# A change to a kernel

A Trainium2 kernel in raw Bass. Each change is traced through the code before it is run; then its result is given, and at the end why.

## The inputs

From the reference program:

~~~python
kernel_name = 'mk_dlrm_tower_d1_rec_r8_059f27'
~~~

The reference program's inputs, by name, type and shape:

~~~text
dense_ctx: float32 [2048, 16]
ids: int32 [2048, 26]
tbl_0: float32 [12500, 32]
tbl_1: float32 [1000, 32]
tbl_2: float32 [1250, 32]
tbl_3: float32 [1250, 32]
tbl_4: float32 [1250, 32]
tbl_5: float32 [1000, 32]
tbl_6: float32 [12500, 32]
tbl_7: float32 [1250, 32]
tbl_8: float32 [12500, 32]
tbl_9: float32 [1250, 32]
tbl_10: float32 [12500, 32]
tbl_11: float32 [12500, 32]
tbl_12: float32 [12500, 32]
tbl_13: float32 [125000, 32]
tbl_14: float32 [12500, 32]
tbl_15: float32 [125000, 32]
tbl_16: float32 [1000, 32]
tbl_17: float32 [12500, 32]
tbl_18: float32 [125000, 32]
tbl_19: float32 [12500, 32]
tbl_20: float32 [125000, 32]
tbl_21: float32 [1250, 32]
tbl_22: float32 [1250, 32]
tbl_23: float32 [125000, 32]
tbl_24: float32 [1250, 32]
tbl_25: float32 [1250, 32]
W_top1: float32 [272, 512]
b_top1: float32 [512]
W_top2: float32 [512, 256]
b_top2: float32 [256]
W_top3: float32 [256, 1]
L0_rec_W1: float32 [128, 26, 26]
L0_rec_b1: float32 [128]
L0_rec_W2: float32 [128, 128, 26]
L0_rec_b2: float32 [128]
~~~

## The kernel

This version passes the check below. Lines that stand in the diff are not repeated here, as marked.

~~~python
from contextlib import ExitStack
import concourse.bass as bass
from concourse import mybir
F32 = mybir.dt.float32
I32 = mybir.dt.int32
U32 = mybir.dt.uint32
ALU = mybir.AluOpType
ACT = mybir.ActivationFunctionType
P = 128
F = 26
K = 32
Q4 = P // K
NB = 2048
BLK = 2 * P
BLOCKS = NB // BLK
# ... lines 16 to 71 stand in the diff
        def sb(name, shape, dt=F32):
            return ctx.enter_context(nc.sbuf_tensor(name + "_sb", shape, dt))
# ... lines 74 to 89 stand in the diff
        GA = sb("gram_ab", [P, 2, BLK])
        w1_sb = sb("w1", [P, F, F])
        w1s = sb("w1_sym", [P, V1W])
        w2_sb = sb("w2", [P, F, H])
        scale_sb = sb("scale", [P, NS])
# ... lines 95 to 103 stand in the diff
        wt2_sb = sb("w_top2", [P, D1 // P, D2])
        bt2_sb = sb("b_top2", [P, D2 // P])
        wt3_sb = sb("w_top3", [P, D2 // P])
# ... lines 107 to 120 stand in the diff
        s_bk = sem("cin_bias_ready")
# ... lines 122 to 174 stand in the diff
            with pool.Fori(0, BLOCKS) as g:
                for u in range(2):
                    pool.wait_ge(s_et[u], g + FREE)
                    pool.tensor_copy(idx[u][:], idx_all[:, 2 * g + u, :]).then_inc(s_idx[u], 1)
                    pool.wait_ge(s_idx[u], g + 1)
                    pool.nop(nofuse=True)
                    for f in range(F):
                        pool.indirect_dma_start(
                            out=E[u][:, f * K:(f + 1) * K], out_offset=None, in_=tables[f],
                            in_offset=bass.IndirectOffsetOnAxis(ap=idx[u][:, f:f + 1].bitcast(U32), axis=0),
# ... lines 185 to 204 stand in the diff
                for s in range(4 * i, min(4 * i + 4, NS)):
# ... lines 206 to 370 stand in the diff
                dve.tensor_tensor(V[:, 4 * i:4 * i + n, :],
# ... lines 372 to 401 stand in the diff
    from concourse import mybir
    from concourse.bass_utils import run_bass_kernel_spmd as run
    nc = bacc.Bacc("TRN2", target_bir_lowering=False, num_devices=1)
    arrays = {}
    def given(name, a):
        arrays[name] = np.ascontiguousarray(a)
        return nc.dram_tensor(name, arrays[name].shape, mybir.dt.from_np(arrays[name].dtype),
                              kind="ExternalInput").ap()
    args = [
        given("ids", inputs["ids"]),
        [given(f"tbl_{f}", inputs[f"tbl_{f}"]) for f in range(F)],
        given("dense_t", np.asarray(inputs["dense_ctx"]).T),
        given("w1", inputs["L0_rec_W1"]),
        given("w2t", np.asarray(inputs["L0_rec_W2"]).transpose(1, 2, 0)),
        given("b1", np.asarray(inputs["L0_rec_b1"]).reshape(H, 1)),
        given("b2", np.asarray(inputs["L0_rec_b2"]).reshape(H, 1)),
        given("w_top1_in", inputs["W_top1"]),
        given("b_top1_in", np.asarray(inputs["b_top1"]).reshape(D1 // P, P).T),
        given("w_top2_in", inputs["W_top2"]),
        given("b_top2_in", np.asarray(inputs["b_top2"]).reshape(D2 // P, P).T),
        given("w_top3_in", np.asarray(inputs["W_top3"]).reshape(D2 // P, P).T),
        given("weight_scale", weight_scale(np)),
        given("identity", np.eye(P, dtype=np.float32)),
    ]
    out = nc.dram_tensor("y_out", (NB, 1), F32, kind="ExternalOutput").ap()
    dlrm_program(nc, *args, out)
    return run(nc, [arrays], core_ids=[0]).results[0]["y_out"]
~~~

## The check

Each version is built for the chip and then run in the instruction-level simulator with its race detector on. The run must end, and the outputs must be finite and agree with the reference within bounds. A version can fail by a data race, a semaphore race, a deadlock, NaN or inf, wrong values, a read of memory that it has not written, or a refusal by the build. The simulator fills memory that was never written with NaN and refuses most reads of bytes that still belong to an earlier tile. The race detector takes semaphore waits and drains, with what follows from them, as order. Queue order serves between TensorE's matmuls and transposes, except in the row-tile case below; on another engine it does not order a compute instruction's write after an earlier compute instruction's read, whatever the distance. It also counts as data races, when nothing orders them, two engines on one PSUM bank and 32-partition quadrant, reads included; two matmuls from different row tiles of one tiling mode into one bank and quadrant; and two Pool instructions in which different Q7 cores both read or both write the same 16 partitions, the cores being counted from each operand's start partition. A wait on an engine's compute instruction covers its earlier compute instructions. Most reads of SBUF or PSUM bytes last written under another tensor's name are refused, padding included.

## Change 1, to the kernel above

~~~diff
--- before.py
+++ after.py
@@ -16,56 +16,67 @@
 OCT = 4
 H = 128
 D1, D2, DC = 512, 256, 16
-NA, NX = 13, 5
-NY = NA - 2
-J0 = NY
+P1, P2, C2, C1, S1, S2 = 0, 4, 8, 13, 15, 20
+NA = C1
 def triangle(lo, hi):
     return [(l, l + 1, l, hi) for l in range(lo, hi)]
-SEG_A = [(0, NX, NX, NY), (NY, NA, 0, NY), (NY, NY + 1, NY, NA), (NY + 1, NA, NY + 1, NA)]
-SEG_XY = triangle(0, NX) + triangle(NX, NY)
-SEG_B = triangle(NA, F)
 def place(segs, c):
     out = []
     for s in segs:
         out.append((c,) + s)
         c += (s[1] - s[0]) * (s[3] - s[2])
     return out, c
-PA, C_XY = place(SEG_A, F)
-PXY, C_B = place(SEG_XY, C_XY)
-PB, NQ = place(SEG_B, C_B)
-R0 = C_B
-R1 = NQ - C_XY
-N0 = F - J0 + 1
-N1 = F + 1
+SEG_A, C_S = place(triangle(C1, S1) + [(C1, S1, S1, F), (S1, S2, S2, F)], F)
+SEG_S, C_ONE = place(triangle(S1, S2) + triangle(S2, F), C_S)
+SEG_P, C_B = place(triangle(P1, P2) + triangle(P2, C2), C_ONE + 1)
+SEG_B, NQ = place([(P1, P2, P2, C2), (P1, C2, C2, C1)] + triangle(C2, C1), C_B)
+LO0, HI0 = NA, C_B
+LO1, HI1 = C_S, NQ
+R0, R1 = HI0 - LO0, HI1 - LO1
+N0 = 1 + S1
+N1 = F - C2 + 1
+NC = F + 2
 GJ = 9
-S_J0, S_U, S_G0, S_J1 = 0, F - J0, F - J0 + 1, F - J0 + 2
-S_G1, S_AB = S_J1 + F, S_J1 + F + 1
+S_G0 = 0
+S_J0 = 1
+S_J1 = S_J0 + S1
+S_G1 = S_J1 + F - C2
+S_AB = S_G1 + 1
 NS = S_AB + 2
-V1W = F * F + 2
+V1W = NA * F + (F - NA) ** 2 + 1
+assert R0 <= P and R1 <= P and N0 * Q4 * 8 <= 512 and N1 * Q4 * 4 <= 512 and V1W <= 512
 def weight_scale(np):
     pair = {}
-    for c, l0, l1, m0, m1 in PA + PXY + PB:
+    for c, l0, l1, m0, m1 in SEG_A + SEG_S + SEG_P + SEG_B:
         for l in range(l0, l1):
             for m in range(m0, m1):
-                pair[c + (l - l0) * (m1 - m0) + m - m0] = (min(l, m), max(l, m))
+                pair[c + (l - l0) * (m1 - m0) + m - m0] = (l, m)
     w = np.zeros((P, NS), np.float32)
     times = {1: 6, 2: 2, 3: 1}
-    for r in range(F, R0):
-        l, m = pair[r]
-        w[r, S_G0] = 0.5 if l == m else 1.0
-        for j in range(max(J0, m), F):
-            w[r, S_J0 + j - J0] = 1.0 / times[len({l, m, j})]
-    w[:F, S_U] = 1.0
-    for r in range(R1):
-        l, m = pair[C_XY + r]
-        if l >= NA:
-            w[r, S_G1] = 0.5 if l == m else 1.0
-        for j in range(F):
-            own = (j < NA or j >= m) if l >= NA else (j < NY and (j >= m or j < NX <= l))
-            if own:
-                w[r, S_J1 + j] = 1.0 / times[len({l, m, j})]
+    for c, (l, m) in pair.items():
+        once = {j: 1.0 / times[len({l, m, j})] for j in range(F)}
+        if LO0 <= c < HI0:
+            r = c - LO0
+            if l >= NA:
+                w[r, S_G0] = 0.5 if l == m else 1.0
+                js = [j for j in range(S1) if j < NA or j <= l]
+            else:
+                js = [j for j in range(C2) if j >= m or (j < P2 <= l)]
+            for j in js:
+                w[r, S_J0 + j] = once[j]
+        if LO1 <= c < HI1:
+            r = c - LO1
+            if l < NA:
+                w[r, S_G1] = 0.5 if l == m else 1.0
+                js = [j for j in range(C2, F) if j >= m]
+            else:
+                js = [j for j in range(S1, F) if j >= m or (j < S2 <= l)]
+            for j in js:
+                w[r, S_J1 + j - C2] = once[j]
+    w[C_ONE - LO0, S_J0:S_J0 + S1] = 1.0
+    w[C_ONE - LO1, S_J1 + S1 - C2:S_J1 + F - C2] = 1.0
     w[:GJ * NA, S_AB] = 1.0
-    w[:(F - NA - GJ) * NA, S_AB + 1] = 1.0
+    w[:(NA - GJ) * NA, S_AB + 1] = 1.0
     return w
 def dlrm_program(nc, ids, tables, dense_t, w1, w2t, b1, b2, wt1, bt1, wt2, bt2, wt3, scale, ident, out):
     with ExitStack() as ctx:
@@ -74,16 +85,18 @@
         def sem(name):
             return ctx.enter_context(nc.semaphore(name))
         bank = ctx.enter_context(nc.psum_tensor("bank", [P, 8, 512], F32))
-        shared = sb("shared", [P, max(F * V1W, (N0 + N1) * BLK + NS * H)])
+        T_BANK = (0, 1)
+        HALF_BANK = (2, 3)
+        Z_BANK = (7, 6)
+        T_W, V_W = (N0 + N1) * BLK, NS * H
+        shared = sb("shared", [P, max(F * V1W, T_W + V_W)])
         V1 = shared[:, 0:F * V1W].rearrange("p (j x) -> p j x", x=V1W)
-        V1p = V1[:, :, 0:F * F].rearrange("p j (l m) -> p j l m", m=F)
         T0 = shared[:, 0:N0 * BLK].rearrange("p (j b) -> p j b", b=BLK)
-        T1 = shared[:, N0 * BLK:(N0 + N1) * BLK].rearrange("p (j b) -> p j b", b=BLK)
-        V = shared[:, (N0 + N1) * BLK:(N0 + N1) * BLK + NS * H].rearrange("p (s h) -> p s h", h=H)
-        Qb = [sb(f"products{u}", [P, max(NQ * K, NS * P)]) for u in range(2)]
-        Q = [q[:, 0:NQ * K].rearrange("p (c b) -> p c b", b=K) for q in Qb]
-        SP = Qb[1][:, 0:NS * P].rearrange("p (s r) -> p s r", r=P)
-        BD = [sb(f"blockdiag{u}", [P, K, Q4, N1]) for u in range(2)]
+        T1 = shared[:, N0 * BLK:T_W].rearrange("p (j b) -> p j b", b=BLK)
+        V = shared[:, T_W:T_W + V_W].rearrange("p (s h) -> p s h", h=H)
+        Q = [sb(f"products{u}", [P, NQ, K]) for u in range(2)]
+        SP = Q[1][:].rearrange("p c b -> p (c b)")[:, 0:NS * P].rearrange("p (s r) -> p s r", r=P)
+        BD = [sb(f"blockdiag{u}", [P, K, Q4, NC]) for u in range(2)]
         E = [sb(f"embedding{u}", [P, F * K]) for u in range(2)]
         idx_all = sb("idx_all", [P, NB // P, F], I32)
         idx = [sb(f"idx{u}", [P, F], I32) for u in range(2)]
@@ -95,9 +108,7 @@
         ident_sb = sb("ident", [P, P])
         b_sb = sb("cin_bias", [P, 2])
         bk_sb = sb("cin_bias_k", [P, 2])
-        dense_y = sb("dense_and_y", [K + 1, NB])
-        dense_sb = dense_y[0:DC, :]
-        y_sb = dense_y[K:K + 1, :]
+        dense_sb = sb("dense", [DC, NB])
         wt1_sb = sb("w_top1", [P, 2, D1])
         wt1d_sb = sb("w_top1_dense", [DC, D1])
         bt1_sb = sb("b_top1", [P, D1 // P])
@@ -107,14 +118,17 @@
         z_sb = sb("z", [P, 2, BLK])
         h1_sb = sb("h1", [P, D1 // P, BLK])
         h2_sb = sb("h2", [P, D2 // P, BLK])
+        y_sb = sb("y", [1, BLK])
         s_ids = sem("ids_loaded")
-        s_wload = sem("cin_weights_loaded")
+        s_w1load = sem("w1_loaded")
+        s_w2load = [sem(f"w2_loaded{n}") for n in range(2)]
+        s_cload = sem("constants_loaded")
         s_tload = sem("top_weights_loaded")
-        s_zero = sem("zeroed")
+        s_zero = sem("blockdiag_zeroed")
+        s_ones = sem("blockdiag_ones")
         s_w1s = sem("w1_sym_ready")
         s_v1 = sem("v1_products_ready")
-        s_v1a = sem("v1_copied_by_act")
-        s_v1d = sem("v1_copied_by_dve")
+        s_v1c = [sem("v1_copied_by_act"), sem("v1_copied_by_dve")]
         s_add = sem("weight_sums_step")
         s_vt = sem("weights_transposed")
         s_v = sem("weights_scaled")
@@ -122,53 +136,57 @@
         s_idx = [sem(f"tile_indices_copied{u}") for u in range(2)]
         s_emb = [sem(f"embeddings_gathered{u}") for u in range(2)]
         s_et = [sem(f"embeddings_transposed{u}") for u in range(2)]
-        s_q = [sem(f"products_ready{u}") for u in range(2)]
-        s_bd = [sem(f"blockdiag_ready{u}") for u in range(2)]
+        s_q = [sem(f"tile_operands_ready{u}") for u in range(2)]
         s_p0 = sem("octet_rows0_ready")
-        s_p1 = [sem(f"octet_rows1_ready{u}") for u in range(2)]
+        s_p1 = [sem(f"half_rows1_ready{u}") for u in range(2)]
         s_e0 = [sem(f"rows0_copied{r}") for r in range(2)]
-        s_e1 = [sem(f"rows1_copied{r}") for r in range(2)]
+        s_e1 = [sem(f"rows1_copied{k}") for k in range(2)]
         s_gab = sem("gram_ab_moved")
-        s_z = sem("z_ready")
-        s_za = sem("z1_copied_by_act")
-        s_zd = sem("z2_copied_by_dve")
+        s_z2 = sem("z2_ready")
+        s_z1 = sem("z1_ready")
+        s_zc = sem("z_copied")
         s_h1 = sem("h1_ready")
-        s_h1a = sem("h1_copied_by_act")
-        s_h1d = sem("h1_copied_by_dve")
+        s_h1c = sem("h1_copied")
         s_h2 = sem("h2_ready")
-        s_h2a = sem("h2_copied_by_act")
-        s_h2d = sem("h2_copied_by_dve")
+        s_h2c = sem("h2_copied")
         s_y = sem("y_ready")
-        s_yd = sem("y_copied_by_dve")
+        s_yc = sem("y_copied")
         s_out = sem("y_stored")
         FREE = 1
         GATHERED = 16 * F
-        W_LOADS = 16 * 7
-        T_LOADS = 16 * 7
+        HALVES = 2 * OCT
         QUADS = -(-NS // 4)
+        M1, M2 = D1 // P, D2 // P
         block = ctx.enter_context(nc.Block())
         @block.sync
         def _(sp):
-            sp.dma_start(idx_all[:], ids.rearrange("(t p) f -> p t f", p=P)).then_inc(s_ids, 16)
-            for dst, src in ((w1_sb[:], w1), (w2_sb[:], w2t), (scale_sb[:], scale), (ident_sb[:], ident),
-                             (w1s[:, F * F:F * F + 1], b1), (b_sb[:, 0:1], b1), (b_sb[:, 1:2], b2)):
-                sp.dma_start(dst, src).then_inc(s_wload, 16)
-            for dst, src in ((dense_sb, dense_t),
+            sp.dma_start(w1_sb[:], w1).then_inc(s_w1load, 16)
+            sp.dma_start(w1s[:, V1W - 1:V1W], b1).then_inc(s_w1load, 16)
+            sp.dma_start(w2_sb[:, 0:6, :], w2t[:, 0:6, :]).then_inc(s_w2load[0], 16)
+            sp.dma_start(w2_sb[:, 6:F, :], w2t[:, 6:F, :]).then_inc(s_w2load[1], 16)
+            for dst, src in ((scale_sb[:], scale), (ident_sb[:], ident), (b_sb[:, 0:1], b1), (b_sb[:, 1:2], b2)):
+                sp.dma_start(dst, src).then_inc(s_cload, 16)
+            for dst, src in ((dense_sb[:], dense_t),
                              (wt1_sb[:], wt1[0:2 * H].rearrange("(c p) n -> p c n", p=P)),
                              (wt1d_sb[:], wt1[2 * H:2 * H + DC]),
                              (wt2_sb[:], wt2.rearrange("(c p) n -> p c n", p=P)),
                              (bt1_sb[:], bt1), (bt2_sb[:], bt2), (wt3_sb[:], wt3)):
                 sp.dma_start(dst, src).then_inc(s_tload, 16)
-            with sp.Fori(0, BLOCKS) as g:
+            def spread_gram(g):
                 for r in range(2):
                     sp.wait_ge(s_e0[r], OCT * (g + 1) + FREE)
-                sp.wait_ge(s_z, g + FREE)
-                for n in range(F - NA):
-                    r = n % GJ * NA
-                    sp.dma_start(GA[r:r + NA, n // GJ, :], T0[0:NA, NA - J0 + n, :]).then_inc(s_gab, 16)
-            sp.wait_ge(s_yd, BLOCKS)
-            sp.dma_start(out.rearrange("b o -> o b"), y_sb).then_inc(s_out, 16)
-            sp.wait_ge(s_out, 16)
+                for j in range(NA):
+                    r = j % GJ * NA
+                    sp.dma_start(GA[r:r + NA, j // GJ, :], T0[0:NA, 1 + j, :]).then_inc(s_gab, 16)
+            def store(g):
+                sp.wait_ge(s_yc, g + 1)
+                sp.dma_start(out.rearrange("(g b) o -> g o b", b=BLK)[g], y_sb[:]).then_inc(s_out, 16)
+            spread_gram(0)
+            with sp.Fori(1, BLOCKS) as g:
+                spread_gram(g)
+                store(g - 1)
+            store(BLOCKS - 1)
+            sp.wait_ge(s_out, 16 * (BLOCKS + FREE))
         @block.gpsimd
         def _(pool):
             pool.wait_ge(s_ids, 16)
@@ -185,20 +203,18 @@
                         ).then_inc(s_emb[u], 16)
         @block.tensor
         def _(pe):
-            pe.wait_ge(s_wload, W_LOADS)
+            pe.wait_ge(s_w1load, 32)
             pe.wait_ge(s_w1s, 1)
-            half = V1W // 2
             for j in range(F):
-                if j >= 4:
-                    pe.wait_ge((s_v1a, s_v1d)[j % 2], (j - 4) // 2 + 1)
-                b = j % 4 * 2
-                for n in range(2):
-                    mm = pe.matmul(bank[:, b + n, 0:half], w2_sb[:, j, :], w1s[:, n * half:(n + 1) * half],
-                                   start=True, stop=True)
-                mm.then_inc(s_v1, 1)
-            pe.wait_ge(s_v1a, F // 2)
-            pe.wait_ge(s_v1d, F // 2)
+                if j in (0, 6):
+                    pe.wait_ge(s_w2load[j // 6], 16)
+                if j >= 8:
+                    pe.wait_ge(s_v1c[j % 2], (j - 8) // 2 + 1)
+                pe.matmul(bank[:, j % 8, 0:V1W], w2_sb[:, j, :], w1s[:], start=True, stop=True).then_inc(s_v1, 1)
+            for k in range(2):
+                pe.wait_ge(s_v1c[k], F // 2)
             pe.wait_ge(s_add, 4)
+            pe.wait_ge(s_cload, 16 * 4)
             for i in range(QUADS):
                 if i >= 8:
                     pe.wait_ge(s_v, i - 7)
@@ -206,165 +222,220 @@
                     mm = pe.transpose(bank[:, i % 8, s % 4 * H:(s % 4 + 1) * H], SP[:, s, :], ident_sb[:])
                 mm.then_inc(s_vt, 1)
             pe.wait_ge(s_v, QUADS)
-            pe.wait_ge(s_tload, T_LOADS)
-            pe.sem_inc(s_z, FREE)
+            pe.sem_inc(s_z1, FREE)
             for u in range(2):
                 pe.sem_inc(s_p1[u], FREE)
-            with pe.Fori(0, BLOCKS) as g:
-                for u in range(2):
-                    pe.wait_ge(s_q[u], g + 1)
-                    pe.wait_ge(s_bd[u], g + 1)
-                    for o in range(OCT):
-                        r = o % 2
-                        pe.wait_ge(s_e0[r], OCT * g + 2 * u + o // 2 + FREE)
-                        for b in range(8):
-                            mm = pe.matmul(bank[0:R0, r, b * Q4 * N0:(b + 1) * Q4 * N0],
-                                           Q[u][:, 0:R0, 8 * o + b], BD[u][:, 8 * o + b, :, J0:N1],
-                                           start=True, stop=True)
-                        mm.then_inc(s_p0, 1)
-                        pe.wait_ge(s_e1[r], OCT * g + 2 * u + o // 2 + FREE)
-                        for b in range(8):
-                            mm = pe.matmul(bank[0:R1, 2 + 2 * r + b // 4, b % 4 * Q4 * N1:(b % 4 + 1) * Q4 * N1],
-                                           Q[u][:, C_XY:NQ, 8 * o + b], BD[u][:, 8 * o + b, :, :],
-                                           start=True, stop=True)
+            def tile_sums(g, u):
+                pe.wait_ge(s_q[u], g + 1)
+                for o in range(OCT):
+                    r = o % 2
+                    pe.wait_ge(s_e0[r], OCT * g + 2 * u + o // 2 + FREE)
+                    for b in range(8):
+                        mm = pe.matmul(bank[0:R0, T_BANK[r], b * Q4 * N0:(b + 1) * Q4 * N0],
+                                       Q[u][:, LO0:HI0, 8 * o + b], BD[u][:, 8 * o + b, :, 0:N0],
+                                       start=True, stop=True)
+                    mm.then_inc(s_p0, 1)
+                    for k in range(2):
+                        pe.wait_ge(s_e1[k], HALVES * g + OCT * u + o + FREE)
+                        for b in range(4):
+                            mm = pe.matmul(bank[0:R1, HALF_BANK[k], b * Q4 * N1:(b + 1) * Q4 * N1],
+                                           Q[u][:, LO1:HI1, 8 * o + 4 * k + b],
+                                           BD[u][:, 8 * o + 4 * k + b, :, NC - N1:NC], start=True, stop=True)
                         mm.then_inc(s_p1[u], 1)
+            def z_rows0(g):
                 for r in range(2):
                     pe.wait_ge(s_e0[r], OCT * (g + 1) + FREE)
-                    pe.wait_ge(s_e1[r], OCT * (g + 1) + FREE)
-                for s in range(N0):
-                    pe.matmul(bank[:, 6, 0:BLK], V[0:R0, S_J0 + s, :], T0[0:R0, s, :], start=(s == 0), stop=False)
-                for s in range(F):
-                    pe.matmul(bank[:, 6, 0:BLK], V[0:R1, S_J1 + s, :], T1[0:R1, s, :], start=False, stop=(s == F - 1))
-                pe.matmul(bank[:, 7, 0:BLK], V[0:R0, S_G0, :], T0[0:R0, N0 - 1, :], start=True, stop=False)
-                pe.matmul(bank[:, 7, 0:BLK], V[0:R1, S_G1, :], T1[0:R1, N1 - 1, :], start=False, stop=False)
-                pe.wait_ge(s_gab, 16 * (F - NA) * (g + 1))
-                for c, rows in enumerate((GJ * NA, (F - NA - GJ) * NA)):
-                    mm = pe.matmul(bank[:, 7, 0:BLK], V[0:rows, S_AB + c, :], GA[0:rows, c, :],
+                for s in range(1, N0):
+                    pe.matmul(bank[:, Z_BANK[1], 0:BLK], V[0:R0, s, :], T0[0:R0, s, :], start=(s == 1), stop=False)
+            def z_rest(g):
+                for k in range(2):
+                    pe.wait_ge(s_e1[k], HALVES * (g + 1) + FREE)
+                for s in range(N1 - 1):
+                    mm = pe.matmul(bank[:, Z_BANK[1], 0:BLK], V[0:R1, S_J1 + s, :], T1[0:R1, s, :],
+                                   start=False, stop=(s == N1 - 2))
+                mm.then_inc(s_z2, 1)
+                pe.matmul(bank[:, Z_BANK[0], 0:BLK], V[0:R0, S_G0, :], T0[0:R0, 0, :], start=True, stop=False)
+                pe.matmul(bank[:, Z_BANK[0], 0:BLK], V[0:R1, S_G1, :], T1[0:R1, N1 - 1, :], start=False, stop=False)
+                pe.wait_ge(s_gab, 16 * NA * (g + 1))
+                for c, rows in enumerate((GJ * NA, (NA - GJ) * NA)):
+                    mm = pe.matmul(bank[:, Z_BANK[0], 0:BLK], V[0:rows, S_AB + c, :], GA[0:rows, c, :],
                                    start=False, stop=(c == 1))
-                mm.then_inc(s_z, 1)
-                pe.wait_ge(s_za, g + 1)
-                pe.wait_ge(s_zd, g + 1)
-                for c in range(D1 // P):
+                mm.then_inc(s_z1, 1)
+            def top1(g):
+                pe.wait_ge(s_zc, 2 * (g + 1))
+                for c in range(M1):
                     n = slice(c * P, (c + 1) * P)
-                    pe.matmul(bank[:, 2 + c, 0:BLK], wt1d_sb[:, n], dense_sb[:, bass.ds(g * BLK, BLK)],
-                              start=True, stop=False)
-                    pe.matmul(bank[:, 2 + c, 0:BLK], wt1_sb[:, 0, n], z_sb[:, 0, :], start=False, stop=False)
-                    pe.matmul(bank[:, 2 + c, 0:BLK], wt1_sb[:, 1, n], z_sb[:, 1, :],
+                    h = bank[:, Z_BANK[c % 2], 0:BLK]
+                    if c >= 2:
+                        pe.wait_ge(s_h1c, M1 * g + c - 1)
+                    pe.matmul(h, wt1_sb[:, 0, n], z_sb[:, 0, :], start=True, stop=False)
+                    pe.matmul(h, wt1_sb[:, 1, n], z_sb[:, 1, :], start=False, stop=False)
+                    pe.matmul(h, wt1d_sb[:, n], dense_sb[:, bass.ds(g * BLK, BLK)],
                               start=False, stop=True).then_inc(s_h1, 1)
-                pe.wait_ge(s_h1a, 2 * (g + 1))
-                pe.wait_ge(s_h1d, 2 * (g + 1))
-                for c in range(D2 // P):
-                    for k in range(D1 // P):
-                        mm = pe.matmul(bank[:, c, 0:BLK], wt2_sb[:, k, c * P:(c + 1) * P], h1_sb[:, k, :],
-                                       start=(k == 0), stop=(k == D1 // P - 1))
+            def top2(g):
+                pe.wait_ge(s_h1c, M1 * (g + 1))
+                for c in range(M2):
+                    for k in range(M1):
+                        mm = pe.matmul(bank[:, Z_BANK[1 - c], 0:BLK], wt2_sb[:, k, c * P:(c + 1) * P], h1_sb[:, k, :],
+                                       start=(k == 0), stop=(k == M1 - 1))
                     mm.then_inc(s_h2, 1)
-                pe.wait_ge(s_h2a, g + 1)
-                pe.wait_ge(s_h2d, g + 1)
-                for k in range(D2 // P):
-                    mm = pe.matmul(bank[0:1, 6, 0:BLK], wt3_sb[:, k:k + 1], h2_sb[:, k, :],
-                                   start=(k == 0), stop=(k == D2 // P - 1))
+            def top3(g):
+                pe.wait_ge(s_h2c, M2 * (g + 1))
+                for k in range(M2):
+                    mm = pe.matmul(bank[0:1, Z_BANK[0], 0:BLK], wt3_sb[:, k:k + 1], h2_sb[:, k, :],
+                                   start=(k == 0), stop=(k == M2 - 1))
                 mm.then_inc(s_y, 1)
+            tile_sums(0, 0)
+            tile_sums(0, 1)
+            z_rows0(0)
+            z_rest(0)
+            pe.wait_ge(s_tload, 16 * 7)
+            with pe.Fori(1, BLOCKS) as g:
+                tile_sums(g, 0)
+                top1(g - 1)
+                tile_sums(g, 1)
+                top2(g - 1)
+                pe.wait_ge(s_h2c, M2 * (g - 1) + 1)
+                z_rows0(g)
+                top3(g - 1)
+                pe.wait_ge(s_yc, g)
+                z_rest(g)
+            top1(BLOCKS - 1)
+            top2(BLOCKS - 1)
+            top3(BLOCKS - 1)
         @block.scalar
         def _(act):
+            act.dma_start(idx_all[:], ids.rearrange("(t p) f -> p t f", p=P)).then_inc(s_ids, 16)
+            for u in range(2):
+                ins = act.memzero(BD[u][:])
+            ins.then_inc(s_zero, 1)
             for j in range(0, F, 2):
                 act.wait_ge(s_v1, j + 1)
-                b = j % 4 * 2
-                act.activation(V1[:, j, :].rearrange("p (n x) -> p n x", n=2), bank[:, b:b + 2, 0:V1W // 2],
-                               ACT.Copy).then_inc(s_v1a, 1)
-            act.wait_ge(s_zero, 1)
+                act.activation(V1[:, j, :], bank[:, j % 8, 0:V1W], ACT.Copy).then_inc(s_v1c[0], 1)
             act.wait_ge(s_add, 4)
-            T0o = T0.rearrange("p j (u q o b) -> p u o j q b", u=2, q=Q4, o=OCT)
-            T1o = T1.rearrange("p j (u q o k b) -> p u o k j q b", u=2, q=Q4, o=OCT, k=2)
+            act.wait_ge(s_cload, 16 * 4)
+            act.wait_ge(s_tload, 16 * 7)
+            act.mul(bk_sb[:], b_sb[:], float(K)).then_inc(s_bk, 1)
+            act.wait_ge(s_bk, 1)
+            act.sem_inc(s_out, 16 * FREE)
             for r in range(2):
                 act.sem_inc(s_e0[r], FREE)
                 act.sem_inc(s_e1[r], FREE)
-            with act.Fori(0, BLOCKS) as g:
-                act.wait_ge(s_z, g + FREE)
-                for u in range(2):
-                    act.wait_ge(s_et[u], g + 1 + FREE)
-                    act.wait_ge(s_p1[u], OCT * g + FREE)
-                    for q in range(Q4):
-                        rows = slice(q * K, (q + 1) * K)
-                        ins = act.activation(BD[u][rows, :, q, 0:F],
-                                             Q[u][rows, 0:F, :].rearrange("p i b -> p b i"), ACT.Copy)
-                    ins.then_inc(s_bd[u], 1)
-                    for o in range(OCT):
-                        r = o % 2
-                        n = 2 * OCT * g + OCT * u + o
-                        act.wait_ge(s_p0, n + 1)
-                        act.activation(T0o[0:R0, u, o],
-                                       bank[0:R0, r, :].rearrange("p (b q j) -> p j q b", b=8, q=Q4),
-                                       ACT.Copy).then_inc(s_e0[r], 1)
-                        act.wait_ge(s_p1[u], OCT * g + o + 1 + FREE)
-                        for k in range(2):
-                            ins = act.activation(
-                                T1o[0:R1, u, o, k],
-                                bank[0:R1, 2 + 2 * r + k, 0:4 * Q4 * N1].rearrange("p (b q j) -> p j q b", b=4, q=Q4),
-                                ACT.Copy)
-                        ins.then_inc(s_e1[r], 1)
-                act.wait_ge(s_bk, 1)
-                act.wait_ge(s_z, g + 1 + FREE)
-                act.activation(z_sb[:, 0, :], bank[:, 7, 0:BLK], ACT.Identity, bias=bk_sb[:, 0:1]).then_inc(s_za, 1)
-                for c in (0, 2):
-                    act.wait_ge(s_h1, 4 * g + c + 1)
-                    act.activation(h1_sb[:, c, :], bank[:, 2 + c, 0:BLK], ACT.Relu,
-                                   bias=bt1_sb[:, c:c + 1]).then_inc(s_h1a, 1)
-                act.wait_ge(s_h2, 2 * g + 1)
-                act.activation(h2_sb[:, 0, :], bank[:, 0, 0:BLK], ACT.Relu,
-                               bias=bt2_sb[:, 0:1]).then_inc(s_h2a, 1)
+            T0o = T0.rearrange("p j (u q o b) -> p u o j q b", u=2, q=Q4, o=OCT)
+            T1o = T1.rearrange("p j (u q o k b) -> p u o k j q b", u=2, q=Q4, o=OCT, k=2)
+            def copy_sums(g, u):
+                if u == 0:
+                    act.wait_ge(s_z1, g + FREE)
+                for o in range(OCT):
+                    r = o % 2
+                    act.wait_ge(s_p0, HALVES * g + OCT * u + o + 1)
+                    act.activation(T0o[0:R0, u, o],
+                                   bank[0:R0, T_BANK[r], :].rearrange("p (b q j) -> p j q b", b=8, q=Q4),
+                                   ACT.Copy).then_inc(s_e0[r], 1)
+                    for k in range(2):
+                        act.wait_ge(s_p1[u], HALVES * g + 2 * o + k + 1 + FREE)
+                        act.activation(T1o[0:R1, u, o, k],
+                                       bank[0:R1, HALF_BANK[k], 0:4 * Q4 * N1].rearrange(
+                                           "p (b q j) -> p j q b", b=4, q=Q4),
+                                       ACT.Copy).then_inc(s_e1[k], 1)
+            def copy_z(g):
+                act.wait_ge(s_z2, g + 1)
+                act.activation(z_sb[:, 1, :], bank[:, Z_BANK[1], 0:BLK], ACT.Identity,
+                               bias=bk_sb[:, 1:2]).then_inc(s_zc, 1)
+                act.wait_ge(s_z1, g + 1 + FREE)
+                act.activation(z_sb[:, 0, :], bank[:, Z_BANK[0], 0:BLK], ACT.Identity,
+                               bias=bk_sb[:, 0:1]).then_inc(s_zc, 1)
+            def copy_h1(g):
+                for c in range(M1):
+                    act.wait_ge(s_h1, M1 * g + c + 1)
+                    act.activation(h1_sb[:, c, :], bank[:, Z_BANK[c % 2], 0:BLK], ACT.Relu,
+                                   bias=bt1_sb[:, c:c + 1]).then_inc(s_h1c, 1)
+            def copy_h2(g):
+                for c in range(M2):
+                    act.wait_ge(s_h2, M2 * g + c + 1)
+                    act.activation(h2_sb[:, c, :], bank[:, Z_BANK[1 - c], 0:BLK], ACT.Relu,
+                                   bias=bt2_sb[:, c:c + 1]).then_inc(s_h2c, 1)
+            def copy_y(g):
+                act.wait_ge(s_out, 16 * (g + FREE))
+                act.wait_ge(s_y, g + 1)
+                act.activation(y_sb[:], bank[0:1, Z_BANK[0], 0:BLK], ACT.Copy).then_inc(s_yc, 1)
+            copy_sums(0, 0)
+            copy_sums(0, 1)
+            copy_z(0)
+            with act.Fori(1, BLOCKS) as g:
+                copy_sums(g, 0)
+                copy_h1(g - 1)
+                copy_sums(g, 1)
+                copy_h2(g - 1)
+                copy_y(g - 1)
+                copy_z(g)
+            copy_h1(BLOCKS - 1)
+            copy_h2(BLOCKS - 1)
+            copy_y(BLOCKS - 1)
         @block.vector
         def _(dve):
             for u in range(2):
                 dve.sem_inc(s_et[u], FREE)
-            dve.memset(w1s[:, F * F + 1:V1W], 0.0)
-            dve.wait_ge(s_wload, W_LOADS)
-            dve.tensor_tensor(w1s[:, 0:F * F].rearrange("p (l m) -> p l m", m=F), w1_sb[:],
-                              w1_sb[:].rearrange("p l m -> p m l"), ALU.add).then_inc(s_w1s, 1)
-            dve.tensor_scalar(bk_sb[:], b_sb[:], float(K), None, ALU.mult).then_inc(s_bk, 1)
-            for u in range(2):
-                dve.memset(BD[u][:], 0.0)
+            def pairs(t, j0, j1, l0, l1, m0, m1):
+                low = t[:, :, 0:NA * F].rearrange("p j (l m) -> p j l m", m=F)
+                high = t[:, :, NA * F:V1W - 1].rearrange("p j (l m) -> p j l m", m=F - NA)
+                if l1 <= NA:
+                    return low[:, j0:j1, l0:l1, m0:m1]
+                if m1 <= NA:
+                    return low[:, j0:j1, m0:m1, l0:l1].rearrange("p j m l -> p j l m")
+                return high[:, j0:j1, l0 - NA:l1 - NA, m0 - NA:m1 - NA]
+            w1v = w1s[:].unsqueeze(1)
+            turned = w1_sb[:].rearrange("p m l -> p l m")
+            dve.wait_ge(s_w1load, 32)
+            dve.tensor_tensor(pairs(w1v, 0, 1, 0, NA, 0, F).squeeze(1), w1_sb[:, 0:NA, :], turned[:, 0:NA, :], ALU.add)
+            dve.tensor_tensor(pairs(w1v, 0, 1, NA, F, NA, F).squeeze(1), w1_sb[:, NA:F, NA:F],
+                              turned[:, NA:F, NA:F], ALU.add).then_inc(s_w1s, 1)
             dve.memset(SP, 0.0).then_inc(s_add, 1)
-            dve.wait_ge(s_add, 1)
+            dve.memset(Q[0][:, C_ONE, :], 1.0)
+            dve.wait_ge(s_zero, 1)
             for u in range(2):
                 for q in range(Q4):
-                    ins = dve.memset(BD[u][q * K:(q + 1) * K, :, q, F:N1], 1.0)
-            ins.then_inc(s_zero, 1)
+                    for c in (0, NC - 1):
+                        ins = dve.memset(BD[u][q * K:(q + 1) * K, :, q, c:c + 1], 1.0)
+            ins.then_inc(s_ones, 1)
             for j in range(1, F, 2):
                 dve.wait_ge(s_v1, j + 1)
-                b = j % 4 * 2
-                dve.tensor_copy(V1[:, j, :].rearrange("p (n x) -> p n x", n=2),
-                                bank[:, b:b + 2, 0:V1W // 2]).then_inc(s_v1d, 1)
-            dve.wait_ge(s_v1a, F // 2)
-            dve.wait_ge(s_v1d, F // 2)
-            sums = [(S_J0, J0, F, 0, PA + PXY), (S_J1, 0, NY, C_XY, PXY), (S_J1, 0, F, C_XY, PB)]
-            def target(s0, j0, j1, c0, seg):
+                dve.tensor_copy(V1[:, j, :], bank[:, j % 8, 0:V1W]).then_inc(s_v1c[1], 1)
+            for k in range(2):
+                dve.wait_ge(s_v1c[k], F // 2)
+            dve.wait_ge(s_add, 1)
+            dve.wait_ge(s_w1s, 1)
+            sums = [(S_J0, LO0, 0, NA, SEG_A + SEG_S), (S_J0, LO0, NA, S1, SEG_A + SEG_S), (S_J0, LO0, 0, C2, SEG_P),
+                    (S_J1 - C2, LO1, S1, F, SEG_S), (S_J1 - C2, LO1, C2, F, SEG_P + SEG_B)]
+            parts = [(s0, c0, j0, j1, seg) for s0, c0, j0, j1, segs in sums for seg in segs]
+            def target(s0, c0, j0, j1, seg):
                 c, l0, l1, m0, m1 = seg
                 n = (l1 - l0) * (m1 - m0)
-                return SP[:, s0:s0 + j1 - j0, c - c0:c - c0 + n].rearrange("p j (l m) -> p j l m", l=l1 - l0)
-            for s0, j0, j1, c0, segs in sums:
-                for seg in segs:
-                    c, l0, l1, m0, m1 = seg
-                    ins = dve.tensor_tensor(target(s0, j0, j1, c0, seg), V1p[:, j0:j1, l0:l1, m0:m1],
-                                            V1p[:, m0:m1, l0:l1, j0:j1].rearrange("p m l j -> p j l m"), ALU.add)
+                return SP[:, s0 + j0:s0 + j1, c - c0:c - c0 + n].rearrange("p j (l m) -> p j l m", l=l1 - l0)
+            for s0, c0, j0, j1, seg in parts:
+                _, l0, l1, m0, m1 = seg
+                ins = dve.tensor_tensor(target(s0, c0, j0, j1, seg), pairs(V1, j0, j1, l0, l1, m0, m1),
+                                        pairs(V1, m0, m1, l0, l1, j0, j1).rearrange("p m l j -> p j l m"), ALU.add)
             ins.then_inc(s_add, 1)
             dve.wait_ge(s_add, 2)
-            for s0, j0, j1, c0, segs in sums:
-                for seg in segs:
-                    c, l0, l1, m0, m1 = seg
-                    ins = dve.tensor_tensor(target(s0, j0, j1, c0, seg), target(s0, j0, j1, c0, seg),
-                                            V1p[:, l0:l1, m0:m1, j0:j1].rearrange("p l m j -> p j l m"), ALU.add)
+            for s0, c0, j0, j1, seg in parts:
+                _, l0, l1, m0, m1 = seg
+                ins = dve.tensor_tensor(target(s0, c0, j0, j1, seg), target(s0, c0, j0, j1, seg),
+                                        pairs(V1, l0, l1, m0, m1, j0, j1).rearrange("p l m j -> p j l m"), ALU.add)
             ins.then_inc(s_add, 1)
-            w1p = w1s[:, 0:F * F].rearrange("p (l m) -> p l m", m=F)
-            dve.tensor_copy(SP[:, S_U, 0:F], V1[:, :, F * F])
-            for s, c0, segs in ((S_G0, 0, PA + PXY), (S_G1, C_XY, PB)):
+            dve.tensor_copy(SP[:, S_J0:S_J0 + S1, C_ONE - LO0], V1[:, 0:S1, V1W - 1])
+            dve.tensor_copy(SP[:, S_J1 + S1 - C2:S_J1 + F - C2, C_ONE - LO1], V1[:, S1:F, V1W - 1])
+            for s, c0, segs in ((S_G0, LO0, SEG_A + SEG_S), (S_G1, LO1, SEG_P + SEG_B)):
                 for c, l0, l1, m0, m1 in segs:
                     n = (l1 - l0) * (m1 - m0)
-                    dve.tensor_copy(SP[:, s, c - c0:c - c0 + n].rearrange("p (l m) -> p l m", l=l1 - l0),
-                                    w1p[:, l0:l1, m0:m1])
-            for c, (ja, jb) in enumerate(((NA, NA + GJ), (NA + GJ, F))):
-                ins = dve.tensor_copy(SP[:, S_AB + c, 0:(jb - ja) * NA].rearrange("p (j i) -> p j i", i=NA),
-                                      w1p[:, ja:jb, 0:NA])
+                    dve.tensor_copy(SP[:, s:s + 1, c - c0:c - c0 + n].rearrange("p s (l m) -> p s l m", l=l1 - l0),
+                                    pairs(w1v, 0, 1, l0, l1, m0, m1))
+            for c, (ja, jb) in enumerate(((0, GJ), (GJ, NA))):
+                ins = dve.tensor_copy(
+                    SP[:, S_AB + c:S_AB + c + 1, 0:(jb - ja) * (F - NA)].rearrange("p s (j i) -> p s j i", i=F - NA),
+                    pairs(w1v, 0, 1, ja, jb, NA, F))
             ins.then_inc(s_add, 1)
+            dve.wait_ge(s_cload, 16 * 4)
             for i in range(QUADS):
                 n = min(4, NS - 4 * i)
                 dve.wait_ge(s_vt, i + 1)
@@ -372,30 +443,23 @@
                                   bank[:, i % 8, 0:n * H].rearrange("p (s h) -> p s h", h=H),
                                   scale_sb[:, 4 * i:4 * i + n].unsqueeze(2).broadcast_to([P, n, H]),
                                   ALU.mult).then_inc(s_v, 1)
+            dve.memset(Q[1][:, C_ONE, :], 1.0)
             with dve.Fori(0, BLOCKS) as g:
                 for u in range(2):
                     dve.wait_ge(s_emb[u], GATHERED * (g + 1))
-                    dve.wait_ge(s_p1[u], OCT * g + FREE)
+                    dve.wait_ge(s_p1[u], HALVES * g + FREE)
                     dve.transpose(Q[u][:, 0:F, :].rearrange("p i b -> p (i b)"), E[u][:]).then_inc(s_et[u], 1)
                     dve.wait_ge(s_et[u], g + 1 + FREE)
-                    for c, l0, l1, m0, m1 in PA + PXY + PB:
+                    for q in range(Q4):
+                        rows = slice(q * K, (q + 1) * K)
+                        dve.tensor_copy(BD[u][rows, :, q, 1:1 + F], Q[u][rows, 0:F, :].rearrange("p i b -> p b i"))
+                    for c, l0, l1, m0, m1 in SEG_A + SEG_S + SEG_P + SEG_B:
                         L, M = l1 - l0, m1 - m0
                         ins = dve.tensor_tensor(
                             Q[u][:, c:c + L * M, :].rearrange("p (l m) b -> p l m b", l=L),
                             Q[u][:, l0:l1, :].unsqueeze(2).broadcast_to([P, L, M, K]),
                             Q[u][:, m0:m1, :].unsqueeze(1).broadcast_to([P, L, M, K]), ALU.mult)
                     ins.then_inc(s_q[u], 1)
-                dve.wait_ge(s_z, g + 1 + FREE)
-                dve.tensor_scalar(z_sb[:, 1, :], bank[:, 6, 0:BLK], bk_sb[:, 1:2], None, ALU.add).then_inc(s_zd, 1)
-                for c in (1, 3):
-                    dve.wait_ge(s_h1, 4 * g + c + 1)
-                    dve.tensor_scalar(h1_sb[:, c, :], bank[:, 2 + c, 0:BLK], bt1_sb[:, c:c + 1], 0.0,
-                                      ALU.add, ALU.max).then_inc(s_h1d, 1)
-                dve.wait_ge(s_h2, 2 * g + 2)
-                dve.tensor_scalar(h2_sb[:, 1, :], bank[:, 1, 0:BLK], bt2_sb[:, 1:2], 0.0,
-                                  ALU.add, ALU.max).then_inc(s_h2d, 1)
-                dve.wait_ge(s_y, g + 1)
-                dve.tensor_copy(y_sb[:, bass.ds(g * BLK, BLK)], bank[0:1, 6, 0:BLK]).then_inc(s_yd, 1)
 def kernel(**inputs):
     import numpy as np
     import concourse.bacc as bacc
~~~

### Trace

1. The diff, hunk by hunk.
- Constants: new segment lists, `LO0..HI0` and `LO1..HI1` windows, `N0`, `N1`, `NC`, slot indices, `V1W`, `weight_scale`.
- Buffers: bank names `T_BANK` (0,1), `HALF_BANK` (2,3), `Z_BANK` (7,6); `shared`, `Q`, `SP` and `BD` resized; `dense` and `y` split apart.
- Semaphores: loads split into `s_w1load`, `s_w2load`, `s_cload`; `s_bd` gone; `s_z` becomes `s_z1`/`s_z2`.
- Sync queue: ids moved to the scalar queue, `spread_gram` loses its z wait, per-block store of y.
- PE: V1 matmuls use one bank each; the top layers of block g-1 sit among the tile sums and z matmuls of block g.
- Scalar: zeroes `BD` and copies all sums, z, h1, h2 and y.
- Vector: compact `pairs` layout, ones columns, `BD` copies; the z, h and y work is removed.

2. Numbers. `SEG_A` holds 3+22+30=55 columns, so `C_S`=81. `SEG_S` holds 15+21=36, so `C_ONE`=117. `SEG_P` starts at 118 with 20, so `C_B`=138. `SEG_B` holds 16+40+15=71, so `NQ`=209. R0=138-13=125, R1=209-81=128, N0=16, N1=19, NC=28. T0's bank use is 16·4·8=512 and a half's is 304. `V1W`=338+169+1=508. `S_J1`=16, `S_G1`=34, `S_AB`=35, `NS`=37, `QUADS`=10. All asserts hold.

3. Space. `shared` is 54,784 B, the products 53,504, the blockdiags 28,672; the remaining printed tensors bring the sum to about 194,000 B. The Trainium skill gives about 208 KiB usable, so the margin is near 19 KB.

4. Is every triple counted exactly once? LO0 rows with l>=13 take j<13, or j in {13,14} with j<=l. `SEG_P` rows take j<8 with `j >= m or (j < P2 <= l)`, which covers aaa, aab, abb and bbb of the groups 0-3 and 4-7. LO1 rows with l<13 take j>=8 and j>=m, covering the two-below-13 triples and all below 13 with maximum at least 8. `SEG_S` takes the triples all at or above 15 by the same split. The union is complete and disjoint. Linear terms: the ones row carries j 0..14 in LO0 and 15..25 in LO1.

5. Do T and V indices agree? T0 reads `BD` columns 0:16, so slot 0 is the ones and slot 1+j is embedding j, matching `S_G0=0`, `S_J0=1`. T1 reads columns 9:28, so slot s is embedding 8+s and slot 18 is the ones, matching `S_J1 + s` and `S_G1`. Pair sums: `SEG_A + SEG_S` are all pairs of 13..25, `SEG_P + SEG_B` all pairs of 0..12, and GA holds the cross pairs from T0 rows 0..12 (embeddings 13..25) and slots 1..13. GA has 117 and 52 rows, as the scale sets.

6. `pairs` could fall into the wrong half. With l>=13 and j<13, `pairs(V1, m0, m1, l0, l1, j0, j1)` has its third range ending at or before 13 and takes `low` turned. j in 13..14 takes `high`. l<8 with j 8..25 takes `low` directly. No part mixes ranges across 13 in the `high` branch. All 508 columns of `w1s` are written: 338 and 169 by the adds, column 507 by the b1 load. PE and Vector both wait for 32 on that load semaphore, its full count.

7. Setup hand-offs. V1 matmul j=8 reuses bank 0 after `s_v1c[0]` >= 1, j=9 after `s_v1c[1]` >= 1; each count ends at 13. The weight sums wait `s_add` 1 for the zeroed `SP`; the second pass waits 2; the ones columns (104 and 36) and the G and AB rows touch no target of that pass. V overlaps V1 in `shared`: V is written after `s_vt`, which follows PE's `s_add` 4, so Vector's V1 reads are finished. Scalar's T0 writes also follow `s_add` 4. `Q[1]` column 117 lies inside `SP` (3744 < 4736), but its memset comes after the tenth `s_vt` wait.

8. `BD`. Scalar zeroes both buffers, with `s_zero` on the second; Vector waits, then writes columns 0 and 27. `s_ones` is never waited on. Does PE see the ones? `s_q` rides on a later Vector instruction, and a wait covers earlier ones. The per-tile copy fills 1:27 only, so zeros and ones persist. Reuse waits `s_p1[u]` >= 8g+1; each tile makes 4·2=8 increments, so that covers all reads by PE, and through `s_q` also Vector's own earlier reads of Q.

9. Copy counts. `s_p0`: 8 per block, waited as 8g+4u+o+1. `s_e0[r]`: 4 per block, waited as 4g+2u+o//2+1. `s_e1[k]`: 8 per block, waited as 8g+4u+o+1. For g=0 all PE waits on a bank's first use meet Scalar's `FREE`. For g=7, u=1, o=3, `s_e1` needs 56+4+3+1=64, which is FREE plus the 63 earlier copies.

10. The removed `sp.wait_ge(s_z, g + FREE)`: can GA be overwritten while PE reads it? `spread_gram(g+1)` waits for `s_e0` of block g+1; those Scalar copies follow `act.wait_ge(s_z1, g + FREE)` for that block, and `s_z1` is on the last GA matmul of block g. PE had also waited for every GA load (16·13 per block), so T0 is not rewritten under a DMA. Closed transitively.

11. Banks 6 and 7 through trip g=1. `top1(0)` waits `s_zc` 2, writes 7 then 6; c=2 waits `s_h1c` 1, c=3 waits 2. `top2(0)` waits 4, writes 6 then 7. `s_h2c` 1 frees 6 for `z_rows0(1)`; `top3` waits 2, then writes 7; `s_yc` 1 frees 7 before `z_rest(1)`. The open group in 6 and the new start in 7 share no bank, so no bits are cleared across groups.

12. SBUF reuse: z is rewritten after `s_h1` was waited, h1 after `s_h2`, h2 after `s_y`, y after `s_out` 16(g+1). `s_out` starts at 16 from Scalar, and each store lands before the next one is issued; the final 144 is 16·9.

13. A cycle? Scalar's order (sums, h1, sums, h2, y, z) matches PE's order of producers. Sync runs `spread_gram(g)` before `store(g-1)`, and `z_rest(g)` needs only the former; `copy_y(g-1)` waits on the store of g-2, issued a trip earlier. PE and Scalar both wait for the seven top loads, 112. Nothing waits backwards.

14. Operands: `squeeze` and Scalar's `memzero` are new calls, and the Trainium skill does not say how they lower. Matmul outputs stay within one bank, and the partition slices start at multiples of 32.

15. No fault follows from the printed lines. The riskiest new access is the GA rewrite without its direct wait, closed by `act.wait_ge(s_z1, g + FREE)` ahead of the copies that `spread_gram` awaits. The expectation is a pass, with the two new calls as the remaining doubt.

Verdict before the run: it passes the check (chance of passing: 83 in 100).

### Result

The version passed the check.

## Why change 1 passed

A near version failed with a data race:

~~~text
RaceCondition: Single-core race (core 0)
READ(ident_sb) without proper synchronization with prior op WRITE(ident_sb) that updates constants_loaded to 32, but this READ only waited on constants_loaded >= 0. The prior op is SDMA packets on HWDGE queue of SP (qSPDynamicHW) engines 0,1,2,3,4,5,6,7,8,9,10,11,12,13,14,15 (#5 on engine 0).
Prior Instruction I-57 :  SP DMACopy out=[dt.float32@ident_sb_set:[[128, 128], [1, 128]]] in=[dt.float32@identity_set:[[128, 128], [1, 128]]] queue=qSPDynamicHW mode=Copy oob_is_err=True cce_op=AluOpType.bypass single_packet=False ant_dge_precooked=True  update:S[constants_loaded]+=16
[cut]
~~~

From that version to this one:

~~~diff
--- before.py
+++ after.py
@@ -215,4 +215,5 @@
                 pe.wait_ge(s_v1c[k], F // 2)
             pe.wait_ge(s_add, 4)
+            pe.wait_ge(s_cload, 16 * 4)
             for i in range(QUADS):
                 if i >= 8:
@@ -268,7 +269,8 @@
                     if c >= 2:
                         pe.wait_ge(s_h1c, M1 * g + c - 1)
-                    pe.matmul(h, wt1d_sb[:, n], dense_sb[:, bass.ds(g * BLK, BLK)], start=True, stop=False)
-                    pe.matmul(h, wt1_sb[:, 0, n], z_sb[:, 0, :], start=False, stop=False)
-                    pe.matmul(h, wt1_sb[:, 1, n], z_sb[:, 1, :], start=False, stop=True).then_inc(s_h1, 1)
+                    pe.matmul(h, wt1_sb[:, 0, n], z_sb[:, 0, :], start=True, stop=False)
+                    pe.matmul(h, wt1_sb[:, 1, n], z_sb[:, 1, :], start=False, stop=False)
+                    pe.matmul(h, wt1d_sb[:, n], dense_sb[:, bass.ds(g * BLK, BLK)],
+                              start=False, stop=True).then_inc(s_h1, 1)
             def top2(g):
                 pe.wait_ge(s_h1c, M1 * (g + 1))
@@ -294,4 +296,5 @@
                 tile_sums(g, 1)
                 top2(g - 1)
+                pe.wait_ge(s_h2c, M2 * (g - 1) + 1)
                 z_rows0(g)
                 top3(g - 1)
~~~

The weakest place is the split of the load semaphore. The kernel before had `pe.wait_ge(s_wload, W_LOADS)` ahead of all PE work, which also covered the identity. Now PE starts after `pe.wait_ge(s_w1load, 32)`, and `ident_sb` arrives under `s_cload`, second of four loads.

The transposes read `ident_sb[:]`. The other waits just before the first of them, on `s_v1c` and `s_add` 4, lead back to Vector and Scalar work that has not waited for the constants: Vector's `dve.wait_ge(s_cload, 16 * 4)` comes after its fourth `s_add` increment, and nothing that PE waits for before the transposes follows Scalar's own wait. `pe.wait_ge(s_cload, 16 * 4)` closes this. It asks for the full 64, so loads sharing the semaphore cannot fill the count for one another, as the Trainium skill warns.

The near version lacks that line. Its message names the load of `ident_sb`, which raises `constants_loaded` to 32, and a read that waited on `constants_loaded >= 0`. The printed part does not name the reader; it is likely the first PE transpose, since only the transposes read that tensor. The deciding rule, that a reader must wait for the load's completion, is in the message and also in the Trainium skill.

On a chip. No chip run of this version is shown, and a pass in the simulator leaves that open.

The trace in hindsight. The forecast was right. Step 14's "multiples of 32" holds for the compute operands only: the DMA slices `GA[r:r+NA, j // GJ, :]` start at multiples of 13. The recounted figures stand: R0=125, R1=128, `NQ`=209, 508 columns, 64 for `s_e1`, 144 for `s_out`, and a printed total of 193,940 B. Step 10 holds for GA, and step 11 for banks 6 and 7, including `s_h2c` 1 before `z_rows0(1)`.

The gap is the constants. Step 1 lists `s_cload`, yet no step asks who orders the identity before the transposes; step 7 follows `s_v1c`, `s_add` and `s_vt` only. Step 15 therefore names the GA rewrite as riskiest and misses the read that raced in the near version. The `s_w2load` waits also went unchecked; they hold, at j=0 and j=6, each for 16.

The pass settles for build and simulator the doubt in step 14 about `squeeze` and `memzero`.

To carry over. When one load semaphore is split into several, list every tensor that the old wait covered and find, on each engine that reads it, a wait for the full count of its new semaphore before the first read; another engine's wait helps only if an increment after it is waited on.
